# A change to a kernel

A Trainium2 kernel in Tile for eight cores. Each change is traced through the code before it is run; then its result is given, and at the end why.

## The inputs

From the reference program:

~~~python
kernel_name = 'mk_flamingo_gated_d1_seqx_r4_e34afb'
~~~

The reference program's inputs, by name, type and shape, before any split over the cores:

~~~text
x: bfloat16 [2, 1024, 256]
ctx_1024: bfloat16 [2, 77, 256]
g_xattn: bfloat16 [1]
g_ffn: bfloat16 [1]
L0_xattn_Wq: bfloat16 [256, 256]
L0_xattn_bq: bfloat16 [256]
L0_xattn_Wk: bfloat16 [256, 256]
L0_xattn_bk: bfloat16 [256]
L0_xattn_Wv: bfloat16 [256, 256]
L0_xattn_bv: bfloat16 [256]
L0_xattn_Wo: bfloat16 [256, 256]
L0_xattn_bo: bfloat16 [256]
L0_ffn_router_w: bfloat16 [8, 256]
L0_ffn_w1: bfloat16 [8, 256, 1024]
L0_ffn_b1: bfloat16 [8, 1024]
L0_ffn_w2: bfloat16 [8, 1024, 256]
L0_ffn_b2: bfloat16 [8, 256]
~~~

## The kernel

This version passes the check below.

~~~python
import numpy as np
import ml_dtypes
import concourse.tile as tile
from concourse import bass, mybir
from concourse.libnrt import (
    PhysicalAddress,
    get_dma_mask_from_physical,
    logical_to_physical_core_id,
)
F32 = mybir.dt.float32
BF16 = mybir.dt.bfloat16
ALU = mybir.AluOpType
ACT = mybir.ActivationFunctionType
AX = mybir.AxisListType
NK = 77
NKP = 80
NITER = 4
CAP = 384
SL = 64
GROUPS = [list(range(8))]
PIECES = ((0, 4), (4, 8), (8, 10))
def input_shard_spec():
    return {
        "x": ("core_a", ("core_b", "hbm"), None),
        "ctx_1024": ("core_a", None, None),
    }
def _consts():
    p = np.arange(128)
    c = np.arange(128)
    ca = np.concatenate(
        [np.eye(128), (p[:, None] // 16 == np.arange(8)[None, :])], axis=1
    ).astype(ml_dtypes.bfloat16)
    cb = np.concatenate(
        [
            -np.eye(128),
            (p[:, None] % 16 == np.arange(16)[None, :]),
            (p[:, None] <= c[None, :]),
            np.tile(-64.0 * np.arange(8)[None, :], (128, 1)),
            np.full((128, 8), SL + 0.5),
        ],
        axis=1,
    ).astype(ml_dtypes.bfloat16)
    iota = np.tile(np.arange(1, 513)[None, :], (128, 1)).astype(np.float16)
    cf = np.concatenate(
        [
            np.tile(np.arange(8)[None, :], (128, 1)),
            np.tile(64.0 * np.arange(8)[None, :], (128, 1)),
        ],
        axis=1,
    ).astype(np.float32)
    return ca, cb, iota, cf
def kernel(tc: tile.TileContext, ins: dict, outs: list) -> None:
    nc = tc.nc
    V, S, G, T, SP = nc.vector, nc.scalar, nc.gpsimd, nc.tensor, nc.sync
    ca_n, cb_n, iota_n, cf_n = _consts()
    cad = nc.inline_tensor(ca_n, name="ca_d")
    cbd = nc.inline_tensor(cb_n, name="cb_d")
    iod = nc.inline_tensor(iota_n, name="io_d")
    cfd = nc.inline_tensor(cf_n, name="cf_d")
    tabd = nc.inline_tensor(
        (np.arange(8)[None, :] < np.arange(8)[:, None]).astype(np.float32), name="ctab"
    )
    ins = {k: v[tuple(slice(None) for _ in v.shape)] for k, v in ins.items()}
    x_d, ctx_d = ins["x"], ins["ctx_1024"]
    out = outs[0][:, :, :]
    with (
        tc.sbuf_pool(name="sb", bufs=1) as sb,
        tc.psum_pool(name="ps", bufs=1) as pp,
    ):
        def bank(i, shape, dt=F32):
            return pp.tile(shape, dt, tag=f"b{i}", name=f"ps{i}")
        ca = sb.tile([128, 136], BF16, name="ca")
        cb = sb.tile([128, 288], BF16, name="cb")
        iota = sb.tile([128, 512], mybir.dt.float16, name="iota")
        cf = sb.tile([128, 16], F32, name="cf")
        ident, maskk = ca[:, 0:128], ca[:, 128:136]
        nident, ind16, tri, m64 = cb[:, 0:128], cb[:, 128:144], cb[:, 144:272], cb[:, 272:288]
        iota8, c64 = cf[:, 0:8], cf[:, 8:16]
        xt = sb.tile([128, 2, 256], BF16, name="xt")
        ct = sb.tile([128, 256], BF16, name="ct")
        wq = sb.tile([128, 2, 256], BF16, name="wq")
        wk = sb.tile([128, 2, 256], BF16, name="wk")
        wv = sb.tile([128, 2, 256], BF16, name="wv")
        wo = sb.tile([128, 2, 256], BF16, name="wo")
        rq = sb.tile([1, 256], BF16, name="rq")
        rk = sb.tile([1, 256], BF16, name="rk")
        rv = sb.tile([1, 256], BF16, name="rv")
        ro = sb.tile([1, 264], BF16, name="ro")
        rog = sb.tile([128, 264], BF16, name="rog")
        gt = sb.tile([128, 2], BF16, name="gt")
        sm_rows = sb.tile([98, 128], BF16, name="sm_rows")
        w1 = sb.tile([128, 8, 2, 1024], BF16, name="w1")
        w2 = sb.tile([128, 8, 8, 256], BF16, name="w2")
        msk = sb.tile([1, 8], F32, name="msk")
        ones = sb.tile([128, 256], BF16, name="ones")
        neg = sb.tile([128, 128], BF16, name="neg")
        nmean = sb.tile([128, 128], BF16, name="nmean")
        mhalf = sb.tile([128, 2], F32, name="mhalf")
        kblk = sb.tile([128, 2, NKP, 16], BF16, name="kblk")
        vblk = sb.tile([128, 2, NKP, 16], BF16, name="vblk")
        mskx = sb.tile([1, 8, 128], BF16, name="mskx")
        allr = [sb.tile([64, 7, 256], BF16, name=f"allr{i}") for i in range(4)]
        def half(name):
            return ins[name].rearrange("(k p) d -> p k d", p=128)
        G.memset(mhalf[:], -0.5)
        G.dma_start(
            sm_rows[0:16, :], ins["L0_ffn_router_w"].rearrange("e (k p) -> (e k) p", p=128)
        )
        G.dma_start(
            sm_rows[16:32, :], ins["L0_ffn_b2"].rearrange("e (k p) -> (e k) p", p=128)
        )
        SP.dma_start(xt[:], x_d[0].rearrange("(t p) d -> p t d", p=128))
        S.dma_start(ca[:], cad[:])
        SP.dma_start(ct[:NK, :], ctx_d[0])
        S.dma_start(wk[:], half("L0_xattn_Wk"))
        SP.dma_start(rk[:], ins["L0_xattn_bk"].unsqueeze(0))
        SP.dma_start(wq[:], half("L0_xattn_Wq"))
        SP.dma_start(rq[:], ins["L0_xattn_bq"].unsqueeze(0))
        SP.dma_start(wv[:], half("L0_xattn_Wv"))
        SP.dma_start(rv[:], ins["L0_xattn_bv"].unsqueeze(0))
        SP.dma_start(cb[:], cbd[:])
        SP.dma_start(wo[:], half("L0_xattn_Wo"))
        SP.dma_start(
            sm_rows[32:96, :], ins["L0_ffn_b1"].rearrange("e (t f) -> (e t) f", f=128)
        )
        SP.dma_start(
            sm_rows[96:98, :], ins["L0_xattn_bo"].rearrange("(k p) -> k p", p=128)
        )
        SP.dma_start(gt[:, 0:1], ins["g_xattn"].unsqueeze(0).to_broadcast([128, 1]))
        SP.dma_start(gt[:, 1:2], ins["g_ffn"].unsqueeze(0).to_broadcast([128, 1]))
        for e in range(8):
            SP.dma_start(
                w1[:, e], ins["L0_ffn_w1"][e].rearrange("(k p) f -> p k f", p=128)
            )
            SP.dma_start(
                w2[:, e], ins["L0_ffn_w2"][e].rearrange("(t p) d -> p t d", p=128)
            )
            if e == 0:
                SP.dma_start(ro[:, 0:256], ins["L0_xattn_bo"].unsqueeze(0))
                SP.dma_start(cf[:], cfd[:])
                SP.dma_start(iota[:], iod[:])
                pid = SP.partition_id()
                SP.dma_start(msk[:], tabd[bass.ds(pid, 1), :])
        def stats(nm):
            st = sb.tile([128, 2, 6], F32, name=nm + "st")
            mv = sb.tile([128, 2, 2], F32, name=nm + "mv")
            ve = sb.tile([128, 2], F32, name=nm + "ve")
            rs = sb.tile([128, 2], F32, name=nm + "rs")
            return st, mv, ve, rs
        st, mv, ve, rs = stats("ln1")
        st2, mv2, ve2, rs2 = stats("ln2")
        kT1 = sb.tile([128, NK], BF16, name="kT1")
        ctT = sb.tile([128, 2, NK], BF16, name="ctT")
        ksum = sb.tile([128, 2], F32, name="ksum")
        kbar = sb.tile([128, 2, 8], BF16, name="kbar")
        xn = sb.tile([128, 2, 256], BF16, name="xn")
        xnT = sb.tile([128, 2, 256], BF16, name="xnT")
        qT = sb.tile([128, 2, 256], BF16, name="qT")
        tg = sb.tile([128, 2], F32, name="tg")
        smx = sb.tile([128, 2, 16, 8], F32, name="smx")
        mb = sb.tile([128, 2, 16], F32, name="mb")
        s7 = sb.tile([128, 2, 16], F32, name="s7")
        mx = sb.tile([128, 2, 16], F32, name="mx")
        t0 = sb.tile([128, 2, 16], F32, name="t0")
        rc = sb.tile([128, 2, 16], F32, name="rc")
        dl = sb.tile([128, 2, 8, 16], BF16, name="dl")
        R = [[sb.tile([128, b - a, 128], BF16, name=f"r{t}{a}") for a, b in PIECES] for t in range(2)]
        M = [[sb.tile([128, b - a, 128], BF16, name=f"m{t}{a}") for a, b in PIECES] for t in range(2)]
        vT = sb.tile([128, 2, NK], BF16, name="vT")
        tT = sb.tile([128, 98], BF16, name="tT")
        b1T = tT[:, 32:96]
        rwT = tT[:, 0:16].rearrange("p (e k) -> p e k", k=2)
        b2T = tT[:, 16:32].rearrange("p (e k) -> p e k", k=2)
        rwc = sb.tile([128, 2, 8], BF16, name="rwc")
        woT = sb.tile([128, 2, 256], BF16, name="woT")
        wor = sb.tile([128, 2, 8], BF16, name="wor")
        sd = sb.tile([128, 2], F32, name="sd")
        lgx = sb.tile([128, 2, 8], F32, name="lgx")
        vw = sb.tile([128, 10, 264], BF16, name="vw")
        xc = sb.tile([128, 2, 256], BF16, name="xc")
        nmu = sb.tile([128, 2], F32, name="nmu")
        oh = sb.tile([128, 2, 8], BF16, name="oh")
        ls = sb.tile([128, 2, 8], F32, name="ls")
        m8 = sb.tile([128, 2, 8], F32, name="m8")
        ix = sb.tile([128, 2, 8], mybir.dt.uint32, name="ix")
        th = sb.tile([128, 2, 8], F32, name="th")
        lm = sb.tile([128, 2, 8], F32, name="lm")
        sd2 = sb.tile([128, 2], F32, name="sd2")
        gs = sb.tile([128, 2], F32, name="gs")
        dw = sb.tile([128, 2, 128], BF16, name="dw")
        flag = sb.tile([1, 1], mybir.dt.int32, name="flag")
        se = sb.tile([128, 2], F32, name="se")
        pr = sb.tile([128, 2], F32, name="pr")
        wt = sb.tile([128, 2], F32, name="wt")
        g1 = sb.tile([128, 2, 8], F32, name="g1")
        g2 = sb.tile([128, 2], F32, name="g2")
        PT = sb.tile([128, 4, 256], BF16, name="PT")
        yw = sb.tile([128, 4, 256], BF16, name="yw")
        res = [sb.tile([128, 256], BF16, name=f"res{t}") for t in range(2)]
        with tc.manual_schedule(
            engines={
                mybir.EngineType.PE,
                mybir.EngineType.DVE,
                mybir.EngineType.Activation,
                mybir.EngineType.Pool,
            }
        ):
            V.memset(ones[:], 1.0)
            V.memset(neg[:], -1.0 / 128)
            for blk in (kblk, vblk):
                V.memset(blk[:, 0, :, 8:16], 0.0)
                V.memset(blk[:, 1, :, 0:8], 0.0)
                V.memset(blk[:, 0, NK:, 0:8], 0.0)
                V.memset(blk[:, 1, NK:, 8:16], 0.0)
            V.memset(nmean[:], -1.0 / 256)
            V.memset(smx[:, :, :, 7:8], -1.0)
            pre = sb.tile([1, 1], F32, name="pre")
            S.activation(pre[:], ones[0:1, 0:1], ACT.Gelu)
            warm = bank(7, [128, 256])
            def dummy(n):
                for _ in range(n):
                    T.matmul(warm[:], ones[:, :128], ones[:], start=True, stop=True)
            dummy(11)
            for t in range(2):
                V.bn_stats(st[:, t, :], xt[:, t, :])
                V.bn_aggr(mv[:, t, :], st[:, t, :])
                V.tensor_scalar(ve[:, t : t + 1], mv[:, t, 1:2], 1e-5, None, ALU.add)
                G.tensor_tensor(
                    rs[:, t : t + 1], ve[:, t : t + 1], mhalf[:, t : t + 1], ALU.pow
                )
            ctp = bank(0, [128, 2, NKP], BF16)
            for k in range(2):
                T.transpose(
                    ctp[:, k, :NK], ct[:NK, k * 128 : (k + 1) * 128], ident[:NK, :NK]
                )
            S.copy(ctT[:], ctp[:, :, :NK])
            dummy(3)
            def proj_t(ps, w, r):
                for m in range(2):
                    for k in range(2):
                        T.matmul(
                            ps[:, m, :],
                            w[:, k, m * 128 : (m + 1) * 128],
                            ctT[:, k, :],
                            start=(m == 0 and k == 0),
                            stop=False,
                            skip_group_check=True,
                        )
                for m in range(2):
                    T.matmul(
                        ps[:, m, :],
                        r[:, m * 128 : (m + 1) * 128],
                        ones[0:1, :NK],
                        start=False,
                        stop=True,
                        skip_group_check=True,
                    )
            kps = bank(1, [128, 2, NK])
            proj_t(kps, wk, rk)
            S.copy(kT1[:], kps[:, 1, :])
            def normed(t):
                V.tensor_scalar(
                    xn[:, t, :],
                    xt[:, t, :],
                    mv[:, t, 0:1],
                    rs[:, t : t + 1],
                    ALU.subtract,
                    ALU.mult,
                )
            normed(0)
            V.tensor_tensor(
                kblk[:, 0, :NK, 0:8],
                kps[:, 0, :].unsqueeze(2).to_broadcast([128, NK, 8]),
                maskk.unsqueeze(1).to_broadcast([128, NK, 8]),
                ALU.mult,
            )
            G.tensor_tensor(
                kblk[:, 1, :NK, 8:16],
                kT1[:].unsqueeze(2).to_broadcast([128, NK, 8]),
                maskk.unsqueeze(1).to_broadcast([128, NK, 8]),
                ALU.mult,
            )
            normed(1)
            xtp = [bank(2, [128, 2, 128], BF16), bank(0, [128, 2, 128], BF16)]
            qps = [bank(3, [128, 2, 128]), bank(4, [128, 2, 128])]
            def flip_x(t):
                for k in range(2):
                    T.transpose(
                        xtp[t][:, k, :], xn[:, t, k * 128 : (k + 1) * 128], ident
                    )
                S.copy(xnT[:, :, t * 128 : (t + 1) * 128], xtp[t][:])
            dummy(1)
            flip_x(0)
            for t in range(2):
                for m in range(2):
                    T.matmul(
                        qps[t][:, m, :],
                        rq[:, m * 128 : (m + 1) * 128],
                        ones[0:1, :128],
                        start=(m == 0),
                        stop=False,
                        skip_group_check=True,
                    )
            def q_proj(t):
                for m in range(2):
                    for k in range(2):
                        T.matmul(
                            qps[t][:, m, :],
                            wq[:, k, m * 128 : (m + 1) * 128],
                            xnT[:, k, t * 128 : (t + 1) * 128],
                            start=False,
                            stop=(k == 1),
                            skip_group_check=True,
                        )
                S.activation(
                    qT[:, :, t * 128 : (t + 1) * 128], qps[t][:], ACT.Copy, scale=0.25
                )
            V.tensor_reduce(ksum[:], kps[:], AX.X, ALU.add)
            for m in range(2):
                V.tensor_scalar(
                    kbar[:, m, :], maskk, ksum[:, m : m + 1], 1.0 / NK, ALU.mult, ALU.mult
                )
            SPB = ((5, 6, 3, 1), (5, 3, 4, 5))
            PB = ((0, 1), (3, 4))
            both = []
            P = [[None] * 3, [None] * 3]
            spt = {}
            def score(t, j):
                sp_ = bank(SPB[t][j], [128, NK, 4])
                T.matmul(
                    sp_[:],
                    qT[:, j // 2, t * 128 : (t + 1) * 128],
                    kblk[:, j // 2, :NK, j * 4 : j * 4 + 4],
                    start=True,
                    stop=True,
                )
                spt[t, j] = sp_
            def red(t, j):
                V.tensor_reduce(
                    smx[:, t, j * 4 : j * 4 + 4, 0:7],
                    spt[t, j][:].rearrange("p (j g) h -> p h g j", g=7),
                    AX.X,
                    ALU.max,
                )
            def p_scores(t, pi):
                a, b = PIECES[pi]
                if pi == 2:
                    if not both:
                        both.append(bank(2, [128, 4, 128]))
                    pb = both[0][:, 2 * t : 2 * t + 2, :]
                else:
                    pb = bank(PB[t][pi], [128, 4, 128])
                for i in range(a, b):
                    for m in range(2):
                        T.matmul(
                            pb[:, i - a, :],
                            kblk[:, m, i * 8 : i * 8 + 8, :].rearrange("p k h -> p (k h)"),
                            qT[:, m, t * 128 : (t + 1) * 128],
                            start=(i == a and m == 0 and (t == 0 or pi != 2)),
                            stop=False,
                            skip_group_check=True,
                        )
                P[t][pi] = pb
            mpt = []
            kwb = []
            def keep_warm(n):
                if not kwb:
                    kwb.append(bank(7, [128, 256]))
                for _ in range(n):
                    T.matmul(kwb[0][:], ones[:, :128], ones[:], start=True, stop=True)
            def mean_scores():
                mps = bank(6, [128, 2, 16])
                for t in range(2):
                    for m in range(2):
                        T.matmul(
                            mps[:, t, m * 8 : (m + 1) * 8],
                            qT[:, m, t * 128 : (t + 1) * 128],
                            kbar[:, m, :],
                            start=(t == 0 and m == 0),
                            stop=True,
                            skip_group_check=True,
                        )
                mpt.append(mps)
            def mean_bound():
                V.tensor_scalar(mb[:], mpt[0][:], 1.0 / NK, None, ALU.subtract)
            def tail1(t):
                V.tensor_reduce(mx[:, t], smx[:, t, :, 0:7], AX.X, ALU.max)
                V.tensor_reduce(s7[:, t], smx[:, t], AX.X, ALU.add)
            def tail2(t):
                V.scalar_tensor_tensor(
                    t0[:, t], mx[:, t], 1.0, mb[:, t], ALU.subtract, ALU.max
                )
            def NT(t):
                V.scalar_tensor_tensor(
                    dl[:, t],
                    s7[:, t].unsqueeze(1).to_broadcast([128, 8, 16]),
                    1.0 / 7,
                    t0[:, t].unsqueeze(1).to_broadcast([128, 8, 16]),
                    ALU.mult,
                    ALU.max,
                )
            def U(t, pieces=(0, 2, 1)):
                for pi in pieces:
                    a, b = PIECES[pi]
                    for i in range(a, b):
                        T.matmul(
                            P[t][pi][:, i - a, :],
                            dl[:, t].rearrange("p k h -> p (k h)"),
                            nident,
                            start=False,
                            stop=True,
                            skip_group_check=True,
                        )
            def RA(t):
                for pi in range(2):
                    S.activation(R[t][pi][:], P[t][pi][:], ACT.Relu)
            def R2(t):
                V.tensor_scalar(R[t][2][:], P[t][2][:], 0.0, None, ALU.max)
            def MK(t, pi):
                V.tensor_scalar(M[t][pi][:], R[t][pi][:], 0.0, None, ALU.is_gt)
            smb = []
            def SUM(t, w, pieces):
                if not smb:
                    smb.append(bank(6, [128, 2, 16]))
                    smb.append(bank(5, [128, 2, 16]))
                dst = smb[t][:, w, :]
                if w == 0 and 0 in pieces:
                    T.matmul(
                        dst, neg[:], ones[:, :16], start=True, stop=False, skip_group_check=True
                    )
                for pi in pieces:
                    a, b = PIECES[pi]
                    for i in range(a, b):
                        kk = 80 if i == 9 else 128
                        T.matmul(
                            dst,
                            (R, M)[w][t][pi][:kk, i - a, :],
                            ind16[:kk],
                            start=False,
                            stop=(i == 7),
                            skip_group_check=True,
                        )
            def RC(t):
                V.reciprocal(rc[:, t], smb[t][:, 1, :])
            def DL(t):
                V.scalar_tensor_tensor(
                    dl[:, t],
                    rc[:, t].unsqueeze(1).to_broadcast([128, 8, 16]),
                    1.0,
                    smb[t][:, 0, :].unsqueeze(1).to_broadcast([128, 8, 16]),
                    ALU.min,
                    ALU.mult,
                )
            vpt = []
            def v_proj():
                vps = bank(7, [128, 2, NK])
                proj_t(vps, wv, rv)
                vpt.append(vps)
            def v_copy():
                S.copy(vT[:], vpt[0][:])
                for m in range(2):
                    G.tensor_tensor(
                        vblk[:, m, :NK, m * 8 : m * 8 + 8],
                        vT[:, m, :].unsqueeze(2).to_broadcast([128, NK, 8]),
                        maskk.unsqueeze(1).to_broadcast([128, NK, 8]),
                        ALU.mult,
                    )
                G.tensor_tensor(sd[:], ve[:], rs[:], ALU.mult)
                G.memset(rog[:], 0.0)
                for i in range(4):
                    G.memset(allr[i][:], 0.0)
                G.tensor_copy(
                    mskx[:], msk[:].unsqueeze(2).to_broadcast([1, 8, 128])
                )
            def small_rows():
                tps = bank(7, [128, 98], BF16)
                T.transpose(tps[:], sm_rows[:], ident[:98, :98])
                S.copy(tT[:], tps[:])
            def center():
                rps = bank(7, [128, 2, 8])
                for k in range(2):
                    T.matmul(rps[:, k, :], ident, rwT[:, :, k], start=True, stop=False)
                    T.matmul(rps[:, k, :], nmean[:], rwT[:, :, 0], start=False, stop=False)
                    T.matmul(rps[:, k, :], nmean[:], rwT[:, :, 1], start=False, stop=True)
                S.copy(rwc[:], rps[:])
            def wo_t():
                wtp = bank(7, [128, 2, 256], BF16)
                for k in range(2):
                    for m in range(2):
                        T.transpose(
                            wtp[:, k, m * 128 : (m + 1) * 128],
                            wo[:, m, k * 128 : (k + 1) * 128],
                            ident,
                        )
                S.copy(woT[:], wtp[:])
            def router_rows():
                wrp = bank(7, [128, 5, 8])
                for m in range(2):
                    for k in range(2):
                        T.matmul(
                            wrp[:, m, :],
                            woT[:, k, m * 128 : (m + 1) * 128],
                            rwc[:, k, :],
                            start=(m == 0 and k == 0),
                            stop=(k == 1),
                            skip_group_check=True,
                        )
                for t in range(2):
                    for k in range(2):
                        T.matmul(
                            wrp[:, 2 + t, :],
                            xnT[:, k, t * 128 : (t + 1) * 128],
                            rwc[:, k, :],
                            start=False,
                            stop=(k == 1),
                            skip_group_check=True,
                        )
                for k in range(2):
                    T.matmul(
                        wrp[0:1, 4, :],
                        tT[:, 96 + k : 97 + k],
                        rwc[:, k, :],
                        start=False,
                        stop=(k == 1),
                        skip_group_check=True,
                    )
                S.copy(wor[:], wrp[:, 0:2, :])
                S.copy(ro[:, 256:264], wrp[0:1, 4, :])
                for t in range(2):
                    S.activation(
                        lgx[:, t, :], wrp[:, 2 + t, :], ACT.Copy, scale=sd[:, t : t + 1]
                    )
            vwp = {}
            def vw_mm(i):
                if i % 2 == 0:
                    vwp[i] = bank(7, [128, 2, 256])
                for m in range(2):
                    T.matmul(
                        vwp[i - i % 2][:, i % 2, :],
                        vblk[:, m, i * 8 : i * 8 + 8, :].rearrange("p k h -> p (k h)"),
                        wo[:, m, :],
                        start=(m == 0),
                        stop=(m == 1),
                    )
            def vw_cp(i):
                S.activation(
                    vw[:, i : i + 2, 0:256], vwp[i][:], ACT.Copy, scale=tg[:, 0:1]
                )
            def vw_router():
                wps = bank(7, [128, 10, 8])
                for i in range(10):
                    for m in range(2):
                        T.matmul(
                            wps[:, i, :],
                            vblk[:, m, i * 8 : i * 8 + 8, :].rearrange("p k h -> p (k h)"),
                            wor[:, m, :],
                            start=(i == 0 and m == 0),
                            stop=(m == 1),
                            skip_group_check=True,
                        )
                S.activation(vw[:, :, 256:264], wps[:], ACT.Copy, scale=tg[:, 0:1])
                G.tensor_scalar(rog[0:1, :], ro[:], tg[0:1, 0:1], None, ALU.mult)
            q_proj(0)
            v_proj()
            v_copy()
            flip_x(1)
            score(0, 0)
            score(0, 1)
            q_proj(1)
            score(0, 2)
            red(0, 0)
            score(0, 3)
            red(0, 1)
            p_scores(0, 0)
            red(0, 2)
            mean_scores()
            p_scores(0, 2)
            score(1, 0)
            score(1, 1)
            score(1, 2)
            red(0, 3)
            mean_bound()
            S.activation(tg[:], gt[:], ACT.Tanh)
            tail1(0)
            tail2(0)
            p_scores(0, 1)
            small_rows()
            NT(0)
            U(0)
            S.activation(R[0][0][:], P[0][0][:], ACT.Relu)
            center()
            S.activation(R[0][1][:], P[0][1][:], ACT.Relu)
            red(1, 0)
            red(1, 1)
            score(1, 3)
            R2(0)
            wo_t()
            p_scores(1, 0)
            red(1, 2)
            MK(0, 0)
            MK(0, 2)
            p_scores(1, 2)
            red(1, 3)
            p_scores(1, 1)
            MK(0, 1)
            router_rows()
            tail1(1)
            SUM(0, 0, (0, 2, 1))
            SUM(0, 1, (0, 2, 1))
            vw_mm(0)
            vw_mm(1)
            vw_cp(0)
            tail2(1)
            NT(1)
            U(1)
            RA(1)
            RC(0)
            DL(0)
            R2(1)
            extra = [
                lambda: (vw_mm(2), vw_mm(3), vw_cp(2)),
                lambda: (vw_mm(4), vw_mm(5), vw_cp(4)),
                lambda: vw_mm(6),
                lambda: (vw_mm(7), vw_cp(6)),
                lambda: (vw_mm(8), vw_mm(9), vw_cp(8)),
                vw_router,
                lambda: (attn_pre(0), attn_pre(1)),
            ]
            x1p = [None, None]
            def attn_pre(t):
                x1p[t] = bank(7 * (1 - t), [128, 264])
                T.matmul(
                    x1p[t][:],
                    ones[:, :128],
                    rog[:],
                    start=True,
                    stop=False,
                    skip_group_check=True,
                )
                T.matmul(
                    x1p[t][:, 0:256],
                    ident,
                    xt[:, t, :],
                    start=False,
                    stop=False,
                    skip_group_check=True,
                )
            done = [1, 0]
            t = 0
            while done[1] < NITER:
                for pi in (0, 2, 1):
                    MK(1 - t, pi)
                U(t, (0, 2))
                if done == [1, 0]:
                    SUM(1, 0, (0, 2))
                SUM(1 - t, 1, (0, 2))
                SUM(1 - t, 0, (1,))
                SUM(1 - t, 1, (1,))
                U(t, (1,))
                RA(t)
                R2(t)
                RC(1 - t)
                DL(1 - t)
                done[1 - t] += 1
                extra.pop(0)()
                if done[t] < NITER:
                    SUM(t, 0, (0, 2))
                t = 1 - t
            U(1)
            RA(1)
            R2(1)
            def attn(t, keys=(0, 1, 2, 3, 8, 9, 4, 5, 6, 7)):
                if True:
                    for i in keys:
                        pi = 2 if i > 7 else i // 4
                        a = PIECES[pi][0]
                        kk = 80 if i == 9 else 128
                        T.matmul(
                            x1p[t][:],
                            R[t][pi][:kk, i - a, :],
                            vw[:kk, i, :],
                            start=False,
                            stop=(i == 7),
                            skip_group_check=True,
                        )
            posps = bank(1, [128, 3, 16])
            kw2 = bank(2, [128, 256])
            q2 = sb.tile([128, 2, 8], F32, name="q2")
            q3 = sb.tile([128, 2, 8], F32, name="q3")
            ds = sb.tile([128, 2], F32, name="ds")
            Pm = sb.tile([128, 2, 512], BF16, name="Pm")
            def warm2(n):
                for _ in range(n):
                    T.matmul(kw2[:], ones[:, :128], ones[:], start=True, stop=True)
            def lg(t):
                V.tensor_tensor(ls[:, t, :], x1p[t][:, 256:264], lgx[:, t, :], ALU.add)
            def bn(t):
                V.bn_stats(st2[:, t, :], x1p[t][:, 0:256])
            def aggr(t):
                V.bn_aggr(mv2[:, t, :], st2[:, t, :])
            def var(t):
                V.tensor_scalar(ve2[:, t : t + 1], mv2[:, t, 1:2], 1e-5, None, ALU.add)
                G.tensor_tensor(
                    rs2[:, t : t + 1], ve2[:, t : t + 1], mhalf[:, t : t + 1], ALU.pow
                )
            def centered(t):
                V.tensor_scalar(nmu[:, t : t + 1], mv2[:, t, 0:1], -1.0, None, ALU.mult)
                S.activation(
                    xc[:, t, :], x1p[t][:, 0:256], ACT.Identity, bias=nmu[:, t : t + 1]
                )
            def mxi(t):
                V.max_index(ix[:, t, :], m8[:, t, :], ls[:, t, :])
            def onehot(t):
                V.tensor_tensor(
                    oh[:, t, :], iota8, ix[:, t, 0:1].to_broadcast([128, 8]), ALU.is_equal
                )
            def pos(t):
                T.matmul(
                    posps[:, t, :], neg[:], m64, start=(t == 0), stop=False, skip_group_check=True
                )
                for w in range(2):
                    dst = posps[:, t, w * 8 : w * 8 + 8]
                    if t == 1:
                        T.matmul(
                            dst, ones[:, :128], oh[:, 0, :], start=False, stop=False, skip_group_check=True
                        )
                    T.matmul(dst, tri, oh[:, t, :], start=False, stop=True, skip_group_check=True)
            def place_a(t):
                V.scalar_tensor_tensor(
                    q2[:, t, :], posps[:, t, 8:16], 0.0, oh[:, t, :], ALU.is_le, ALU.mult
                )
            def place_b(t):
                V.scalar_tensor_tensor(
                    q3[:, t, :],
                    posps[:, t, 0:8],
                    1.0,
                    q2[:, t, :],
                    ALU.mult,
                    ALU.mult,
                    accum_out=ds[:, t : t + 1],
                )
            def onehot_slots(t):
                V.tensor_scalar(
                    Pm[:, t, :],
                    iota[:],
                    ds[:, t : t + 1],
                    rs2[:, t : t + 1],
                    ALU.is_equal,
                    ALU.mult,
                )
            CUT = ((0, 128), (128, 512))
            xp = [
                [bank(3, [128, 128]), bank(4, [128, 128])],
                [bank(5, [128, 384]), bank(6, [128, 384])],
            ]
            def dispatch(t, c):
                a, b = CUT[c]
                for k in range(2):
                    T.matmul(
                        xp[c][k][:],
                        xc[:, t, k * 128 : (k + 1) * 128],
                        Pm[:, t, a:b],
                        start=(t == 0),
                        stop=(t == 1),
                        skip_group_check=True,
                    )
            def collect(c):
                V.tensor_copy(xe[c][:, 0], xp[c][0][:])
                S.copy(xe[c][:, 1], xp[c][1][:])
            def below_max(t):
                V.tensor_scalar(
                    lm[:, t, :], ls[:, t, :], m8[:, t, 0:1], 0.5, ALU.subtract, ALU.mult
                )
            def half_tanh(t):
                S.activation(
                    th[:, t, :], lm[:, t, :], ACT.Tanh, scale=rs2[:, t : t + 1]
                )
            def prob_a():
                V.tensor_scalar(th[:], th[:], -1.0, 1.0, ALU.mult, ALU.add)
            def prob_b():
                V.reciprocal(th[:], th[:])
            def prob_c():
                V.tensor_reduce(se[:], th[:], AX.X, ALU.add)
            def prob_d():
                V.tensor_scalar(se[:], se[:], 2.0, -8.0, ALU.mult, ALU.add)
            def prob_e():
                V.reciprocal(pr[:], se[:])
                G.tensor_tensor(pr[:], pr[:], sd2[:], ALU.mult)
            def where(t):
                V.scalar_tensor_tensor(
                    q3[:, t, :],
                    posps[:, t, 0:8],
                    1.0,
                    oh[:, t, :],
                    ALU.mult,
                    ALU.mult,
                    accum_out=gs[:, t : t + 1],
                )
            cntp = posps[0:1, 2, 0:8]
            cnt = sb.tile([1, 8], BF16, name="cnt")
            xe = [
                sb.tile([128, 2, 128], BF16, name="xe0"),
                sb.tile([128, 2, 384], BF16, name="xe1"),
            ]
            attn(0)
            lg(0)
            V.max(m8[:, 0, :], ls[:, 0, :])
            bn(0)
            mxi(0)
            aggr(0)
            onehot(0)
            var(0)
            centered(0)
            attn(1, (0, 1, 2, 3, 8, 9, 4, 5))
            pos(0)
            attn(1, (6, 7))
            warm2(9)
            bn(1)
            lg(1)
            place_a(0)
            aggr(1)
            V.max(m8[:, 1, :], ls[:, 1, :])
            var(1)
            mxi(1)
            place_b(0)
            onehot(1)
            onehot_slots(0)
            G.tensor_tensor(sd2[:], ve2[:], rs2[:], ALU.mult)
            pos(1)
            dispatch(0, 0)
            dispatch(0, 1)
            place_a(1)
            centered(1)
            place_b(1)
            T.matmul(cntp, ones[:, 0:1], oh[:, 0, :], start=False, stop=False, skip_group_check=True)
            T.matmul(cntp, ones[:, 0:1], oh[:, 1, :], start=False, stop=True, skip_group_check=True)
            S.copy(cnt[:], cntp)
            onehot_slots(1)
            below_max(0)
            below_max(1)
            half_tanh(0)
            half_tanh(1)
            warm2(2)
            dispatch(1, 0)
            dispatch(1, 1)
            V.tensor_reduce(flag[:], cnt[:], AX.X, ALU.max)
            collect(0)
            collect(1)
            where(0)
            where(1)
            prob_a()
            warm2(1)
            prob_b()
            most = nc.values_load(
                flag[0:1, 0:1],
                engines=[
                    mybir.EngineType.PE,
                    mybir.EngineType.DVE,
                    mybir.EngineType.Activation,
                ],
                min_val=0,
                max_val=256,
                skip_runtime_bounds_check_because="a count of this core's 256 tokens",
            )
        every = sb.tile([1, 8, 8], BF16, name="every")
        with tc.collective(replica_groups=GROUPS, shared_outs=[every[:]], sems=1) as cc:
            (recv,) = cc.sems
            inc = cc.remote_dma_broadcast_einops(
                every[:], cnt[:], remote_sem=recv, repeat="R p f -> S p R f"
            )
            cc.wait_inc(recv, inc, acquire=[every[:]])
        def offsets():
            offp = bank(6, [128, 8])
            T.matmul(offp[:], ones[0:1, :128], m64[0:1, 0:8], start=True, stop=False)
            for r in range(8):
                T.matmul(
                    offp[:], mskx[:, r, :], every[:, r, :], start=False, stop=(r == 7)
                )
            return offp
        def weight(offp):
            for t in range(2):
                V.scalar_tensor_tensor(
                    g1[:, t, :],
                    offp[:],
                    gs[:, t : t + 1],
                    oh[:, t, :],
                    ALU.add,
                    ALU.mult,
                    accum_out=g2[:, t : t + 1],
                )
            G.tensor_scalar(g2[:], g2[:], CAP + 0.5, tg[:, 1:2], ALU.is_lt, ALU.mult)
            G.tensor_tensor(wt[:], g2[:], pr[:], ALU.mult)
            for t in range(2):
                G.tensor_scalar(
                    dw[:, t, :], ident, wt[:, t : t + 1], None, ALU.mult
                )
        def transpose_slots(h):
            ptp = bank(5, [128, 2, 256])
            for q in range(2):
                for t in range(2):
                    T.matmul(
                        ptp[:, q, t * 128 : (t + 1) * 128],
                        Pm[:, t, (2 * h + q) * 128 : (2 * h + q + 1) * 128],
                        dw[:, t, :],
                        start=(q == 0 and t == 0),
                        stop=True,
                        skip_group_check=True,
                    )
            S.copy(PT[:, 2 * h : 2 * h + 2, :], ptp[:])
        hps, hgs, yps, ybs = {}, {}, {}, {}
        def layer1(e):
            hp = bank((2, 1, 5, 2, 1, 2, 1, 2)[e], [128, 8, SL])
            src, o = (xe[0], e * SL) if e < 2 else (xe[1], e * SL - 128)
            for f in range(8):
                for k in range(2):
                    T.matmul(
                        hp[:, f, :],
                        w1[:, e, k, f * 128 : (f + 1) * 128],
                        src[:, k, o : o + SL],
                        start=(k == 0),
                        stop=(k == 1),
                    )
            hps[e] = hp
        def act1(e):
            hb = sb.tile([128, 8, SL], BF16, name=f"hb{e % 4}", bufs=1)
            V.tensor_tensor(
                hb[:],
                hps[e][:],
                b1T[:, e * 8 : (e + 1) * 8].unsqueeze(2).to_broadcast([128, 8, SL]),
                ALU.add,
            )
            hg = sb.tile([128, 8, SL], BF16, name=f"hg{e % 4}", bufs=1)
            S.activation(hg[:], hb[:], ACT.Gelu)
            hgs[e] = hg
        def layer2(e):
            q, u = e // 2, e % 2
            for dh in range(2):
                if u == 0:
                    yps[q, dh] = bank(3 + dh, [128, 2, SL])
                for f in range(8):
                    T.matmul(
                        yps[q, dh][:, u, :],
                        w2[:, e, f, dh * 128 : (dh + 1) * 128],
                        hgs[e][:, f, :],
                        start=(f == 0),
                        stop=(f == 7),
                    )
        def bias2(q):
            for dh in range(2):
                yb = sb.tile([128, 2, SL], BF16, name=f"yb{dh}", bufs=2)
                V.tensor_tensor(
                    yb[:],
                    yps[q, dh][:],
                    b2T[:, 2 * q : 2 * q + 2, dh].unsqueeze(2).to_broadcast([128, 2, SL]),
                    ALU.add,
                )
                ybs[q, dh] = yb
        def flip(q):
            yt = bank(6, [128, 2, 128], BF16)
            for dh in range(2):
                T.transpose(yt[:, dh, :], ybs[q, dh][:].rearrange("p u s -> p (u s)"), ident)
            S.copy(yw[:, q, :], yt[:])
        def flip_half(q, dh, yt):
            T.transpose(yt[:], ybs[q, dh][:].rearrange("p u s -> p (u s)"), ident)
            S.copy(yw[:, q, dh * 128 : (dh + 1) * 128], yt[:])
        def combine(q, a=0, b=256, last=False):
            for t in range(2):
                T.matmul(
                    x1p[t][:, a:b],
                    PT[:, q, t * 128 : (t + 1) * 128],
                    yw[:, q, a:b],
                    start=False,
                    stop=last,
                    skip_group_check=True,
                )
        with tc.manual_schedule(
            engines={
                mybir.EngineType.PE,
                mybir.EngineType.DVE,
                mybir.EngineType.Activation,
                mybir.EngineType.Pool,
            }
        ):
            layer1(0)
            act1(0)
            prob_c()
            layer1(1)
            act1(1)
            prob_d()
            layer1(2)
            offp = offsets()
            act1(2)
            prob_e()
            weight(offp)
            layer1(3)
            act1(3)
            layer2(0)
            layer2(1)
            bias2(0)
            layer1(4)
            flip(0)
            act1(4)
            layer2(2)
            layer1(5)
            act1(5)
            layer2(3)
            bias2(1)
            layer1(6)
            transpose_slots(0)
            act1(6)
            layer2(4)
            flip(1)
            layer1(7)
            act1(7)
            layer2(5)
            bias2(2)
            transpose_slots(1)
            combine(0)
            layer2(6)
            flip(2)
            combine(1)
            layer2(7)
            bias2(3)
            combine(2)
            yt = [bank(i, [128, 128], BF16) for i in (6, 1)]
        def tail():
            flip_half(3, 0, yt[0])
            flip_half(3, 1, yt[1])
            combine(3, 0, 128)
            combine(3, 128, 256, last=True)
            V.tensor_copy(res[0][:], x1p[0][:, 0:256])
            S.copy(res[1][:], x1p[1][:, 0:256])
        def rest():
            hx = sb.tile([128, 2, 256], BF16, name="hx")
            hxT = sb.tile([128, 2, 256], BF16, name="hxT")
            acc = sb.tile([128, 2, 256], F32, name="acc")
            accb = sb.tile([128, 2, 256], BF16, name="accb")
            ov8 = sb.tile([128, 2, 8], F32, name="ov8")
            wr = sb.tile([128, 2], F32, name="wr")
            V.tensor_tensor(ov8[:], oh[:], q2[:], ALU.subtract)
            V.tensor_tensor(wr[:], wt[:], rs2[:], ALU.mult)
            V.memset(acc[:], 0.0)
            for t in range(2):
                V.tensor_scalar(hx[:, t], xc[:, t], rs2[:, t : t + 1], None, ALU.mult)
            hxp = bank(3, [128, 2, 256], BF16)
            for t in range(2):
                for k in range(2):
                    T.transpose(
                        hxp[:, k, t * 128 : (t + 1) * 128],
                        hx[:, t, k * 128 : (k + 1) * 128],
                        ident,
                    )
            V.tensor_copy(hxT[:], hxp[:])
            for e in range(8):
                hb = sb.tile([128, 8, 256], BF16, name="hbr", bufs=1)
                hg = sb.tile([128, 8, 256], BF16, name="hgr", bufs=1)
                bd = sb.tile([128, 2, 128], BF16, name="bdr", bufs=1)
                for c in range(4):
                    hp = bank((2, 5)[c % 2], [128, 2, 256])
                    for f in range(2):
                        for k in range(2):
                            T.matmul(
                                hp[:, f, :],
                                w1[:, e, k, (2 * c + f) * 128 : (2 * c + f + 1) * 128],
                                hxT[:, k, :],
                                start=(k == 0),
                                stop=(k == 1),
                            )
                    V.tensor_tensor(
                        hb[:, 2 * c : 2 * c + 2],
                        hp[:],
                        b1T[:, e * 8 + 2 * c : e * 8 + 2 * c + 2]
                        .unsqueeze(2)
                        .to_broadcast([128, 2, 256]),
                        ALU.add,
                    )
                    S.activation(hg[:, 2 * c : 2 * c + 2], hb[:, 2 * c : 2 * c + 2], ACT.Gelu)
                for dh in range(2):
                    V.tensor_tensor(
                        bd[:, dh],
                        ident,
                        b2T[:, e, dh : dh + 1].to_broadcast([128, 128]),
                        ALU.mult,
                    )
                for t in range(2):
                    yp = bank(3 + t, [128, 256])
                    T.matmul(
                        yp[:],
                        ones[:, :128],
                        bd[:].rearrange("p k d -> p (k d)"),
                        start=True,
                        stop=False,
                    )
                    for f in range(8):
                        T.matmul(
                            yp[:],
                            hg[:, f, t * 128 : (t + 1) * 128],
                            w2[:, e, f, :],
                            start=False,
                            stop=(f == 7),
                        )
                    V.scalar_tensor_tensor(
                        acc[:, t], yp[:], ov8[:, t, e : e + 1], acc[:, t], ALU.mult, ALU.add
                    )
            for t in range(2):
                V.tensor_scalar(accb[:, t], acc[:, t], wr[:, t : t + 1], None, ALU.mult)
                T.matmul(
                    x1p[t][:, 0:256],
                    ident,
                    accb[:, t],
                    start=False,
                    stop=True,
                    skip_group_check=True,
                )
        with tc.manual_schedule(
            engines={
                mybir.EngineType.PE,
                mybir.EngineType.DVE,
                mybir.EngineType.Activation,
            }
        ):
            with tc.If(most > SL, preferred_fallthrough_block=False) as cmp:
                rest()
                tail()
            with cmp.Else():
                tail()
        ov = out.rearrange("b (c t h p) d -> (t h) p (b c) d", t=2, h=2, p=64)
        with tc.collective(
            replica_groups=GROUPS, shared_outs=[a[:] for a in allr], sems=4
        ) as cc:
            recv = list(cc.sems)
            def piece(i):
                return res[i // 2][(i % 2) * 64 : (i % 2) * 64 + 64, :]
            def arms(act):
                for arm in tc.SwitchCoreId([mybir.EngineType.Pool], n=512):
                    r = arm.logical % 8
                    root = logical_to_physical_core_id(arm.logical - r, arm.node_id_4)
                    act(arm, r, root)
            def wait(arm, root, i):
                total = 0
                for k in range(1, 8):
                    ph = logical_to_physical_core_id(arm.logical + k, arm.node_id_4)
                    total += bin(get_dma_mask_from_physical(ph, root)).count("1")
                cc.wait_inc(recv[i], total, acquire=[allr[i][:]])
            def first(arm, r, root):
                if r == 0:
                    cc.wait_entry_barrier(synchronizes=[])
                    wait(arm, root, 0)
                    return
                rp = PhysicalAddress.from_phys(root)
                for i in range(4):
                    cc.remote_dma(
                        allr[i][:, r - 1],
                        piece(i),
                        remote_sem=recv[i],
                        pid=rp.pnc,
                        routing_id=rp.rid,
                        dma_engine_mask=get_dma_mask_from_physical(arm.pa.phys, root),
                    )
            def later(i):
                def act(arm, r, root):
                    if r == 0:
                        wait(arm, root, i)
                    else:
                        G.engine_nop()
                return act
            for t in range(2):
                SP.dma_start(
                    out.rearrange("b (c t p) d -> t p (b c) d", t=2, p=128)[t][:, 0], res[t][:]
                )
            arms(first)
            S.dma_start(ov[0][:, 1:8], allr[0][:])
            for i in range(1, 4):
                arms(later(i))
                (SP, S)[i % 2 == 0].dma_start(ov[i][:, 1:8], allr[i][:])
~~~

## The check

Each version is built for the chip and then run in the instruction-level simulator with its race detector on. The run must end, and the outputs must be finite and agree with the reference within bounds. A version can fail by a data race, a semaphore race, a deadlock, NaN or inf, wrong values, a read of memory that it has not written, or a refusal by the build. The simulator fills memory that was never written with NaN and refuses most reads of bytes that still belong to an earlier tile. Tile gives a tile its slot at its first write; tiles of one tag take their slots in the order in which the code first writes them, while other ready work may be reordered; a deadlock over slots is found when the kernel is built.

## Change 1, to the kernel above

~~~diff
--- before.py
+++ after.py
@@ -594,8 +594,8 @@
             red(1, 1)
             score(1, 3)
             R2(0)
+            p_scores(1, 0)
             wo_t()
-            p_scores(1, 0)
             red(1, 2)
             MK(0, 0)
             MK(0, 2)
@@ -607,28 +607,28 @@
             tail1(1)
             SUM(0, 0, (0, 2, 1))
             SUM(0, 1, (0, 2, 1))
-            vw_mm(0)
-            vw_mm(1)
-            vw_cp(0)
             tail2(1)
             NT(1)
             U(1)
+            vw_mm(0)
+            vw_mm(1)
             RA(1)
             RC(0)
             DL(0)
             R2(1)
+            vw_cp(0)
             extra = [
-                lambda: (vw_mm(2), vw_mm(3), vw_cp(2)),
+                lambda: vw_mm(2),
+                lambda: (vw_mm(3), vw_cp(2)),
                 lambda: (vw_mm(4), vw_mm(5), vw_cp(4)),
-                lambda: vw_mm(6),
-                lambda: (vw_mm(7), vw_cp(6)),
+                lambda: (vw_mm(6), vw_mm(7), vw_cp(6)),
                 lambda: (vw_mm(8), vw_mm(9), vw_cp(8)),
-                vw_router,
-                lambda: (attn_pre(0), attn_pre(1)),
+                lambda: (vw_router(), attn_pre(0)),
+                lambda: attn_pre(1),
             ]
             x1p = [None, None]
             def attn_pre(t):
-                x1p[t] = bank(7 * (1 - t), [128, 264])
+                x1p[t] = bank(6 * (1 - t), [128, 264])
                 T.matmul(
                     x1p[t][:],
                     ones[:, :128],
@@ -666,9 +666,6 @@
                 if done[t] < NITER:
                     SUM(t, 0, (0, 2))
                 t = 1 - t
-            U(1)
-            RA(1)
-            R2(1)
             def attn(t, keys=(0, 1, 2, 3, 8, 9, 4, 5, 6, 7)):
                 if True:
                     for i in keys:
@@ -683,6 +680,10 @@
                             stop=(i == 7),
                             skip_group_check=True,
                         )
+            attn(0, (0, 1, 2, 3))
+            U(1)
+            RA(1)
+            R2(1)
             posps = bank(1, [128, 3, 16])
             kw2 = bank(2, [128, 256])
             q2 = sb.tile([128, 2, 8], F32, name="q2")
@@ -751,7 +752,7 @@
             CUT = ((0, 128), (128, 512))
             xp = [
                 [bank(3, [128, 128]), bank(4, [128, 128])],
-                [bank(5, [128, 384]), bank(6, [128, 384])],
+                [bank(5, [128, 384]), bank(7, [128, 384])],
             ]
             def dispatch(t, c):
                 a, b = CUT[c]
@@ -802,7 +803,7 @@
                 sb.tile([128, 2, 128], BF16, name="xe0"),
                 sb.tile([128, 2, 384], BF16, name="xe1"),
             ]
-            attn(0)
+            attn(0, (8, 9, 4, 5, 6, 7))
             lg(0)
             V.max(m8[:, 0, :], ls[:, 0, :])
             bn(0)
@@ -870,7 +871,7 @@
             )
             cc.wait_inc(recv, inc, acquire=[every[:]])
         def offsets():
-            offp = bank(6, [128, 8])
+            offp = bank(7, [128, 8])
             T.matmul(offp[:], ones[0:1, :128], m64[0:1, 0:8], start=True, stop=False)
             for r in range(8):
                 T.matmul(
@@ -956,7 +957,7 @@
                 )
                 ybs[q, dh] = yb
         def flip(q):
-            yt = bank(6, [128, 2, 128], BF16)
+            yt = bank(7, [128, 2, 128], BF16)
             for dh in range(2):
                 T.transpose(yt[:, dh, :], ybs[q, dh][:].rearrange("p u s -> p (u s)"), ident)
             S.copy(yw[:, q, :], yt[:])
@@ -1022,7 +1023,7 @@
             layer2(7)
             bias2(3)
             combine(2)
-            yt = [bank(i, [128, 128], BF16) for i in (6, 1)]
+            yt = [bank(i, [128, 128], BF16) for i in (7, 1)]
         def tail():
             flip_half(3, 0, yt[0])
             flip_half(3, 1, yt[1])
~~~

### Trace

1. The diff in its order.
 - `p_scores(1, 0)` (bank 3) moves ahead of `wo_t()` (bank 7).
 - `vw_mm(0)`, `vw_mm(1)` (bank 7) move behind `U(1)`. `vw_cp(0)` moves behind `R2(1)`.
 - `extra` is re-cut: vw_mm(2) alone, vw_mm(3) with its copy, 6 and 7 together, `vw_router` with `attn_pre(0)`, `attn_pre(1)` alone.
 - `x1p[t]` takes bank 6*(1-t): x1p[0] moves from 7 to 6, and x1p[1] stays on 0.
 - `attn(0)` is split: keys 0-3 go ahead of the last `U(1)`, and the rest stay where the call was.
 - xp[1][1], offp, flip's yt and the final yt[0] move from bank 6 to bank 7.

2. `p_scores(1, 0)` first. `PB[1][0]` is 3, and bank 3 held qps[0], score(0,2), then score(1,1) (SPB[1][1]=3). The reader of the last is `red(1, 1)`, written before the moved call. Could PE and DVE block each other? DVE runs NT(0), red(1,0), red(1,1), R2(0); score(1,1) was issued on PE long before. PE therefore waits only for work whose inputs are already queued ahead. `wo_t` reads `wo` and `ident` and writes bank 7, so the two exchanged calls share no buffer.

3. `vw_mm(0)` and `vw_mm(1)`. On bank 7 the preceding tile is wrp, last read by the ACT copies and the lgx activations in `router_rows`. Those stand on ACT before RA(1), and the matmuls they need are ahead of U(1). The order of first writes on tag b7 is warm, vps, tps, rps, wtp, wrp, vwp[0], the same as before. vblk and `wo` have earlier writers.

4. `vw_cp(0)` now follows RA(1) on ACT. RA(1) waits for U(1) on PE, which waits for NT(1) on DVE, which stands ahead of RC(0), DL(0), R2(1). `vw_mm(2)` in the first extra needs the bank that vw_cp(0) frees. On PE it comes after U(0) and the SUM(1, ...) calls of trip 1; none of vw_cp(0)'s inputs sits behind it. No cycle forms.

5. Splitting a pair: vwp[2] gets columns for i=2 in trip 1 and for i=3 in trip 2. Does the second `start=(m == 0)` spoil the first half? By the Trainium skill a first_mm clears the bank's written bits, not its data. Group i=2 has already finished both m, so its sums stay. Between the two, PE writes only banks 0-6. `vwp[i - i % 2]` for i=3 is vwp[2], present under that key. `vw_cp(2)` then copies both halves.

6. The loop by hand, starting from done=[1,0], t=0. Trip 1 gives [1,1] and pops vw_mm(2). Trip 2 (t=1) gives [2,1] and pops vw_mm(3), vw_cp(2). Trip 3 gives [2,2] and pops 4,5. Trip 4 gives [3,2] and pops 6,7. Trip 5 gives [3,3] and pops 8,9. Trip 6 gives [4,3] and pops the router and attn_pre(0). Trip 7 gives [4,4] and pops attn_pre(1). Seven trips meet seven entries. All vw columns 0 to 9 are copied by trip 5, and the router columns 256:264 in trip 6.

7. Is bank 6 free at trip 6? It holds smb[0]. In trip 6, 1-t is 0, so SUM(0,1), SUM(0,0,(1,)), SUM(0,1,(1,)), RC(0), DL(0) precede the pop. After it comes `SUM(t, 0, (0, 2))` with t=1, which is smb[1] on bank 5. Trip 7 handles SUM(1), RC(1), DL(1). DL(0) of trip 6 is therefore the last access to smb[0], and x1p[0]'s first matmul waits on it. DVE reaches it after R2(1), whose U(1) matmuls are ahead on PE. That closes the slot and deadlock questions alike.

8. The early attn_pre(0) reads `rog`. Its writers are G.memset in v_copy and `G.tensor_scalar(rog[0:1, :], ro[:], ...)` in vw_router, which is called first in the same lambda. ro comes from the DMA at e == 0 and from router_rows' copy. The name `attn_pre` is resolved when the lambda runs, after its def, and `x1p = [None, None]` also exists by then. vw_router's wps takes bank 7 after vw_cp(8).

9. attn_pre(1) on bank 0 in trip 7: the former tile is P[0][0], last read by RA(0), which in that trip comes before the pop. No later U(0) exists, as the call after the loop is U(1). Bank 0 is released.

10. `attn(0, (0, 1, 2, 3))` reads R[0][0], written by RA(0) in trip 7, and vw[0:4]. No later writer of R[0] exists. The tile x1p[0] has had its start=True over all 264 columns, so later start=False matmuls add. Keys (8,9,4,5,6,7) complete the ten, each once; `stop=(i == 7)` falls in the second call. The U(1) that follows needs DL(1) of trip 7, independent of attn.

11. Does anything else want bank 6 while x1p[0] lives to the end? Remaining uses: x1p[1] has 0, layer1 has (2,1,5,2,1,2,1,2), layer2 3 and 4, transpose_slots 5, posps 1, kw2 2, xp 3, 4, 5 and 7, offp and flip's yt 7, rest 3, (2,5), 3+t, and the last yt (7,1). `keep_warm` (bank 7) has no printed caller. `mean_scores` and score(0,1) ended early. None is left on 6, so no start=True can clear x1p[0]'s bits.

12. Bank 7 after wps: xp[1][1] (384 fp32, 1536 bytes), offp, flips 0-2, yt[0], in that code order. Each is released by its reader: the S.copy in collect(1), the two V ops in weight, the flip copies. xp[1][1] and xp[1][0] hold separate banks through dispatch(0,1) and dispatch(1,1). No x1p stands on 7 any more, so the first write of xp[1][1] waits only for vw_router's activation. yt[0] is first written in the If arms, with flip(2)'s copy before it. These successions are those formerly on bank 6.

13. Weighing: arithmetic is regrouped only in the accumulation order of x1p[0], which in fact keeps the key order 0-3, 8, 9, 4-7. The riskiest new access is x1p[0]'s early start on bank 6 in trip 6; it is closed by DL(0) preceding `extra.pop(0)()` with only SUM(1, ...) afterwards. No fault was found, so the forecast is a pass.

Verdict before the run: it passes the check (chance of passing: 94 in 100).

### Result

The version passed the check.

## Why change 1 passed

A near version read memory that it had not written, or went out of bounds:

~~~text
concourse.bass_interp.WorkerFailure: Worker process crashed during simulation: 1 (exit code 1), 2 (exit code 1), 3 (exit code 1), 4 (exit code 1), 5 (exit code 1), 6 (exit code 1), 7 (exit code 1), 8 (exit code 1)
Worker 1 raised RuntimeError: Attempt to read data for sbuf tensor vw_213 (id: 79) accessed memory that's partially uninitialized
(The other workers' errors are in this exception's `raised`, and on stderr.)
~~~

From that version to this one:

~~~diff
--- before.py
+++ after.py
@@ -619,8 +619,8 @@
             vw_cp(0)
             extra = [
-                lambda: vw_mm(4),
-                lambda: (vw_mm(5), vw_cp(4)),
-                lambda: vw_mm(6),
-                lambda: (vw_mm(7), vw_cp(6)),
+                lambda: vw_mm(2),
+                lambda: (vw_mm(3), vw_cp(2)),
+                lambda: (vw_mm(4), vw_mm(5), vw_cp(4)),
+                lambda: (vw_mm(6), vw_mm(7), vw_cp(6)),
                 lambda: (vw_mm(8), vw_mm(9), vw_cp(8)),
                 lambda: (vw_router(), attn_pre(0)),
~~~

The easiest place to break is the coverage of `vw`. `attn` reads `vw[:kk, i, :]` for all ten `i`. Columns 0 to 255 of a pair come only from `vw_cp(i)`, and `vw_router` writes columns 256 to 263 alone.

The new `extra` has seven entries for the loop's seven trips. `lambda: (vw_mm(3), vw_cp(2))` and the three copies after it fill pairs 2, 4, 6 and 8 by trip 5, and `vw_cp(0)` fills pair 0 before the loop. Every pair is complete before `attn(0, (0, 1, 2, 3))` is issued after trip 7.

The near version also popped seven entries, so no pop failed. Its list began with `vw_mm(4)`, and `vw_mm(2)`, `vw_mm(3)` and `vw_cp(2)` were called nowhere. Index 2 and 3 therefore held only eight router columns of 264. That matches "partially uninitialized" for `vw_213`; the reader is likely `attn`'s matmul at `i` = 2, since the message names the tensor and not the instruction. The deciding rule comes from the message and the check: a matmul such as `attn`'s may not read bytes never written.

The other risk, `x1p[0]` on bank 6, is kept right by `DL(0)` of trip 6, the last reader of `smb[0]`, written before `extra.pop(0)()`.

On a chip. No chip run of this version is shown, and a pass in the simulator leaves that open.

The trace in hindsight. Step 6 decided it: seven trips against seven entries, and "All vw columns 0 to 9 are copied by trip 5". Recounted, `done` goes [1,1], [2,1], [2,2], [3,2], [3,3], [4,3], [4,4], and the copies 2, 4, 6 and 8 fall in trips 2 to 5. The near version's failure confirms that this coverage carries weight.

Step 7 closed the bank 6 handover: in trip 6 only `SUM(1, 0, (0, 2))` follows the pop, on bank 5. Step 9's bank 0 handover in trip 7 also recounts.

The pass settles, for the simulator, the slot doubts of steps 4, 7 and 12 and the split pair of step 5. No step rested on left-out lines.

To carry over. When a list of deferred calls popped once per loop trip is re-cut, count its entries against the trips and also check that each piece of the buffer they fill, here each pair of `vw`, still has its producing call before the first read. A matching entry count alone does not show this.
